# A change to a kernel

A Trainium2 kernel in raw Bass. Each change is traced through the code before it is run; then its result is given, and at the end why.

## The inputs

The reference program's inputs, by name, type and shape:

~~~text
x: float32 [128, 64, 128]
ctx_1024: float32 [128, 64, 128]
L0_xattn_Wk_w: float32 [128, 128]
L0_xattn_Wk_b: float32 [128]
L0_xattn_Wq_w: float32 [128, 128]
L0_xattn_Wq_b: float32 [128]
L0_xattn_Wv_w: float32 [128, 128]
L0_xattn_Wv_b: float32 [128]
L0_xattn_Wo_w: float32 [128, 128]
L0_xattn_Wo_b: float32 [128]
L0_ffn_qweights: int32 [6, 128, 128]
L0_ffn_scales: float32 [6, 128, 8]
L0_ffn_biases: float32 [6, 128]
L0_ffn_lora_a: float32 [6, 32, 128]
L0_ffn_lora_b: float32 [6, 128, 32]
L0_ffn_ln_gamma: float32 [3, 128]
L0_ffn_ln_beta: float32 [3, 128]
~~~

## The kernel

This version passes the check below. Parts that the changes do not touch are left out, as marked.

~~~python
from contextlib import ExitStack
import concourse.bass as bass
from concourse import mybir
F32 = mybir.dt.float32
F16 = mybir.dt.float16
BF16 = mybir.dt.bfloat16
I32 = mybir.dt.int32
ALU = mybir.AluOpType
ACT = mybir.ActivationFunctionType
AX_X = mybir.AxisListType.X
AX_XY = mybir.AxisListType.XY
BATCH, SEQ, D = 128, 64, 128
HEADS = 16
DH = D // HEADS
TOKENS = BATCH * SEQ
P = 128
TILE = P
CHUNK = 512
TPC = CHUNK // TILE
ADJ = 2
BANDS = HEADS // ADJ
NCHUNK = TOKENS // CHUNK
PPC = CHUNK // (2 * SEQ)
GROUPS = 4
SLOTS = HEADS // GROUPS
# ... lines 26 to 28 left out
RANK = 32
# ... lines 30 to 39 left out
BIAS_ROWS = [ROW_BV, ROW_BO, ROW_BL, ROW_BL + 2, ROW_BL + 4]
# ... lines 41 to 51 left out
def build(nc, x, ctx_in, wk, bk, wq, bq, wv, bv, wo, bo, qw, qs, qb, la, lb, gamma, beta, out):
# ... lines 53 to 55 left out
    q_dram = nc.dram_tensor("q_parts", [NCHUNK, P, 2, 2 * CHUNK], F16, kind="Internal").ap()
    k_dram = nc.dram_tensor("k_parts", [NCHUNK, P, 2, CHUNK], F16, kind="Internal").ap()
    with ExitStack() as es:
        def sb(name, shape, dt=F32):
            return es.enter_context(nc.sbuf_tensor(name, shape, dt))
        def ps(name, shape, dt=F32):
            return es.enter_context(nc.psum_tensor(name, shape, dt))
        def sem(name):
            return es.enter_context(nc.semaphore(name))
        ident = sb("ident", [P, P])
# ... lines 66 to 68 left out
        w_in = {k: sb("w_in_" + k, [P, P]) for k in "qkvo"}
# ... lines 70 to 73 left out
        la_in = sb("la_in", [RANK, NLIN, D])
        lb_in = sb("lb_in", [P, NLIN, RANK])
        wq_sum = sb("wq_sum", [P, 1])
# ... lines 77 to 84 stand in the diff
        row_r1 = sb("row_r1", [NROWS, P])
        row_r2 = sb("row_r2", [NROWS, P])
        bias3 = sb("bias3", [P, P], BF16)
# ... lines 88 to 90 left out
        pick_row = sb("pick_row", [P, len(BIAS_ROWS), P], BF16)
# ... lines 92 to 103 left out
        x_all = sb("x_all", [P, NCHUNK, TPC, D])
# ... lines 105 to 112 left out
        parts = [sb(f"parts{i}", [P, 2, 2, CHUNK], F16) for i in range(2)]
        k_stack = [sb(f"k_stack{i}", [P, GROUPS, CHUNK], F16) for i in range(2)]
        q_stack = [sb(f"q_stack{i}", [P, GROUPS, 2, CHUNK], F16) for i in range(2)]
        v_diag = [sb(f"v_diag{i}", [P, PPC * HEADS * 32]) for i in range(2)]
        negmax = [sb(f"negmax{i}", [P, SEQ], BF16) for i in range(2)]
        probs = [sb(f"probs{i}", [P, BANDS, SEQ, ADJ]) for i in range(4)]
        zsum = [sb(f"zsum{i}", [P, SEQ]) for i in range(2)]
        rz = [sb(f"rz{i}", [P, SEQ]) for i in range(4)]
        att_t = [sb(f"att_t{i}", [P, 2, CHUNK // 2]) for i in range(2)]
# ... lines 122 to 127 left out
        x_rs = [sb(f"x_rs{i}", [P, TPC]) for i in range(2)]
        x_nmr = [sb(f"x_nmr{i}", [P, TPC]) for i in range(2)]
        z = [[sb(f"z{v}_{i}", [P, TPC, D]) for i in range(2 if v == 0 else 1)] for v in range(4)]
# ... lines 131 to 138 stand in the diff
                att_ps[:, :], wo_ps[:, :], work0[:, :], work1[:, :]]
        s_wk_load = sem("s_wk_load")
        s_wq_load = sem("s_wq_load")
# ... lines 142 to 146 left out
        s_wperm = sem("s_wperm")
        s_wq = sem("s_wq")
        s_zero = sem("s_zero")
# ... lines 150 to 153 left out
        s_tr = sem("s_tr")
        s_wready = sem("s_wready")
# ... lines 156 to 161 left out
        s_lint_ps = sem("s_lint_ps")
        s_lint = sem("s_lint")
# ... lines 164 to 166 left out
        s_seed = sem("s_seed")
# ... lines 168 to 189 left out
        s_v = sem("s_v")
        s_att_t = sem("s_att_t")
        s_wo = sem("s_wo")
        s_x2 = sem("s_x2")
# ... lines 194 to 219 left out
        def live(c):
            return not isinstance(c, int) or 0 <= c < NCHUNK
        def some(count):
            return not isinstance(count, int) or count > 0
        def band(head):
            return GROUPS * (head // 2 % 2) + head // SLOTS
        def query0(pair, b):
            return 256 * (pair // 2) + SEQ * (pair % 2) + TILE * b
        def early_steps(eng, c, p, step):
            if isinstance(c, int):
                for t, place in EARLY[eng].items():
                    if place == (c, p):
                        step(t, t % 2)
        def input_part(places, c, p, part):
            if isinstance(c, int):
                for t, place in places.items():
                    if place == (c, p):
# ... lines 237 to 242 stand in the diff
            for c in range(2):
                body(c, c % 2, c // 2)
            with eng.Fori(1, 6) as i:
                body(2 * i, 0, i)
                body(2 * i + 1, 1, i)
            for c in range(12, NCHUNK + 2):
                body(c, c % 2, c // 2)
        def steps(eng, body):
            for t in range(FIRST_STEP, 8):
                body(t, t % 2)
            with eng.Fori(4, 7) as i:
                body(2 * i, 0)
                body(2 * i + 1, 1)
# ... lines 256 to 262 stand in the diff
        def half_tiles(u):
            return range(2 * u, 2 * u + 2)
        def half_columns(u):
            return slice(2 * TILE * u, 2 * TILE * (u + 1))
# ... lines 267 to 286 left out
        def _(sp):
            def store_q(k, par):
                sp.wait_ge(s_q_lo, k + 1)
                sp.dma_start(q_dram[k], parts[par][:, 0, :, :].rearrange("f l t -> f (l t)").unsqueeze(1)
                             .broadcast_to([P, 2, 2 * CHUNK])).then_inc(s_q_out, 16)
# ... lines 292 to 294 left out
            def gather_q(k, par):
                sp.wait_ge(s_q_out, 16 * k)
                src = q_dram[k].rearrange("(g s j) a (l t) -> s (j a l) g t", g=GROUPS, s=SLOTS, l=2)
                for s in range(SLOTS):
                    r = ROWS_PER_SLOT * s
                    sp.dma_start(q_stack[par][r:r + ROWS_PER_SLOT, :, s % 2, :], src[s]).then_inc(s_stack[par], 16)
            def gather_k(k, par):
                sp.wait_ge(s_k_out, 16 * (k + 1))
                src = k_dram[k].rearrange("(g r) l t -> (r l) g t", g=GROUPS)
                for a in range(2):
                    sp.dma_start(k_stack[par][a:P:2, :, :], src).then_inc(s_stack[par], 16)
            def store_first_q(u, l, done):
                sp.wait_ge(done, 1)
                dst = q_dram[0].rearrange("f a (l t) -> f a l t", l=2)[:, :, l, half_columns(u)]
                src = parts[0][:, 0, l, half_columns(u)].unsqueeze(1).broadcast_to([P, 2, 2 * TILE])
                sp.dma_start(dst, src).then_inc(h_q_out[u], 16)
            def gather_first_q(u, stack):
                sp.wait_ge(h_q_out[u], 16 * 2)
                src = q_dram[0].rearrange("(g s j) a (l t) -> s (j a l) g t", g=GROUPS, s=SLOTS, l=2)
                for s in range(SLOTS):
                    r = ROWS_PER_SLOT * s
                    sp.dma_start(q_stack[0][r:r + ROWS_PER_SLOT, :, s % 2, half_columns(u)],
                                 src[s][:, :, half_columns(u)]).then_inc(stack, 16)
            def prologue():
                sp.dma_start(x_all[:, 0, :, :], x_t[0]).then_inc(s_xin[0], 16)
                sp.dma_start(w_in["k"][:, :], wk).then_inc(s_wk_load, 16)
                sp.dma_start(ctx_sb[0][:, :, :], ctx_t[0]).then_inc(s_ctxin[0], 16)
                sp.dma_start(w_in["q"][:, :], wq).then_inc(s_wq_load, 16)
                sp.dma_start(x_all[:, 1, :, :], x_t[1]).then_inc(s_xin[1], 16)
                sp.dma_start(ctx_sb[1][:, :, :], ctx_t[1]).then_inc(s_ctxin[1], 16)
                sp.dma_start(x_all[:, 2, :, :], x_t[2]).then_inc(s_xin[2], 16)
                for k, src in (("v", wv), ("o", wo)):
                    sp.dma_start(w_in[k][:, :], src).then_inc(s_vo_load, 16)
# ... lines 328 to 343 left out
                sp.dma_start(x_all[:, 3, :, :], x_t[3]).then_inc(s_xin[3], 16)
# ... lines 345 to 349 left out
            def chunk(c, par, half):
                if live(c + 2):
                    store_q(c + 2, par)
                if live(c + 4):
                    sp.wait_ge(s_ctx_ps, c + 3)
                    sp.dma_start(ctx_sb[par][:, :, :], ctx_t[c + 4]).then_inc(s_ctxin[par], 16)
                    sp.dma_start(x_all[:, c + 4, :, :], x_t[c + 4]).then_inc(s_xnext[par], 16)
# ... lines 357 to 361 left out
            def step(t, par):
                k = t - 7
                if live(k):
                    sp.wait_ge(p_out, k + 1)
                    sp.dma_start(out_t[k], x_all[:, k, :, :]).then_inc(s_store, 16)
# ... lines 367 to 371 left out
            for u in range(2):
                sp.wait_ge(l_out, u + 1)
                sp.dma_start(out_t[NCHUNK - 1][:, 2 * u:2 * u + 2, :],
                             x_all[:, NCHUNK - 1, 2 * u:2 * u + 2, :]).then_inc(s_store, 16)
            sp.wait_ge(s_store, 16 * (NCHUNK + 1))
        @block.gpsimd
        def _(pool):
            nc.gpsimd.memset(ident[:, :], 0.0).then_inc(s_const, 1)
# ... lines 380 to 408 left out
            def prologue():
                first_scale(0)
                pool.wait_ge(s_const, 2)
                nc.gpsimd.tensor_scalar(centre[:, :], ident[:, :], -1.0 / D, None, ALU.add).then_inc(s_const, 1)
# ... lines 413 to 419 left out
            def chunk(c, par, half):
                for p in range(PPC):
                    n = PPC * c + p
                    mc = c - (p == 0)
# ... lines 424 to 508 left out
        def _(dve):
# ... lines 510 to 523 left out
            def centred_query_weights():
                dve.wait_ge(s_wq_load, 16)
                nc.vector.tensor_reduce(wq_sum[:, :], w_in["q"][:, :], AX_X, ALU.add).then_inc(s_wq, 1)
# ... lines 527 to 529 left out
                nc.vector.tensor_scalar(wq_c[:, :], w_in["q"][:, :], 2.0, wq_mean[:, :], ALU.mult,
                                        ALU.add).then_inc(s_wq, 1)
            def identities():
                dve.wait_ge(s_const, 2)
                nc.vector.tensor_copy(ident_bf[:, :], ident[:, :]).then_inc(s_cast, 1)
                nc.vector.tensor_scalar(neg_ident[:, :], ident[:, :], -1.0, None, ALU.mult).then_inc(s_cast, 1)
            def pick_columns():
# ... lines 537 to 543 stand in the diff
                for i, r in enumerate(BIAS_ROWS):
                    nc.vector.tensor_copy(pick_row[:, i, :], pick[:, r:r + 1].broadcast_to([P, P])).then_inc(s_pick, 1)
            def bias_columns():
                dve.wait_ge(s_row_load, 16 * 7)
                nc.vector.tensor_copy(rows_h[:, :].rearrange("p (h j) -> p h j", j=DH),
                                      rows[:, :].rearrange("p (j h) -> p h j", j=DH)).then_inc(s_wperm, 1)
            def row_sums():
                nc.vector.tensor_tensor(row_mean[:, 0:1], ident[0:NROWS, ROW_BL + 2:ROW_BL + 3],
                                        ident[0:NROWS, ROW_BL + 4:ROW_BL + 5], ALU.add)
# ... lines 553 to 563 left out
            def bias_parts():
                dve.wait_ge(s_zero, 1)
                dve.wait_ge(s_rows_c, 3)
                nc.vector.tensor_copy(bias3[0:NROWS, :], rows_c[:, :]).then_inc(s_split, 1)
                dve.wait_ge(s_split, 1)
                nc.vector.tensor_tensor(row_r1[:, :], rows_c[:, :], bias3[0:NROWS, :], ALU.subtract).then_inc(s_split, 1)
                dve.wait_ge(s_split, 2)
                nc.vector.tensor_copy(bias3[32:32 + NROWS, :], row_r1[:, :]).then_inc(s_split, 1)
# ... lines 572 to 575 left out
                dve.wait_ge(s_split, 5)
                nc.vector.tensor_copy(bias3[64:64 + NROWS, :], row_r2[:, :]).then_inc(s_split, 1)
                dve.wait_ge(s_split, 6)
# ... lines 579 to 591 stand in the diff
                    dve.wait_ge(s_rstd, k)
                input_stats_of(k)
                first_variance(k)
            def first_key_parts():
                dve.wait_ge(s_wready, 4)
                dve.wait_ge(s_k_ps, 1)
                nc.vector.tensor_scalar(parts[0][:, 1, 0, :], work1[:, :], cols_h[:, ROW_BK:ROW_BK + 1], None,
                                        ALU.add).then_inc(s_k_hi, 1)
                dve.wait_ge(s_k_rest, 1)
                nc.vector.tensor_scalar(parts[0][:, 1, 1, :], work1[:, :], cols_h[:, ROW_BK:ROW_BK + 1], None,
# ... lines 602 to 617 left out
            def folded_first_bias():
# ... lines 619 to 627 left out
                dve.wait_ge(s_fold, 4)
                nc.vector.tensor_scalar(la_in[:, 0, :], la_in[:, 0, :], la_mean[:, 1:2], None,
                                        ALU.add).then_inc(s_fold, 1)
# ... lines 631 to 636 stand in the diff
                if some(k):
                    dve.wait_ge(p_rs[v], k)
                nc.vector.scalar_tensor_tensor(ag[:, 1, :], st[:, :, 2], EPS * D, st[:, :, 5], ALU.add, ALU.add)
# ... lines 640 to 643 left out
            def input_stats_ahead(t):
                dve.wait_ge(s_x2, t + 1)
# ... lines 646 to 682 left out
            def chunk(c, par, half):
                for p in range(PPC):
                    n = PPC * c + p
                    if live(c):
                        dve.wait_ge(s_scores, n + 1)
                        if some(n - 1):
                            dve.wait_ge(s_shifted, n - 1)
                        nc.vector.tensor_reduce(negmax[p % 2][:, :],
                                                score_ps[p % 2][:, :].rearrange("p (h k) -> p k h", k=SEQ),
                                                AX_X, ALU.max, negate=True).then_inc(s_negmax, 1)
                    if p == moments_slot(c) and live(c + 3):
                        if not isinstance(c, int) or c + 3 >= 4:
                            dve.wait_ge(s_xnext[1 - par], 16 * (half + par))
                        else:
# ... lines 697 to 702 stand in the diff
                        q = (p - 1) % 2
                        dve.wait_ge(s_exp, m + 1)
                        nc.vector.tensor_reduce(zsum[q][:, :], probs[(p - 1) % 4][:, :, :, :].rearrange("p u k s -> p k u s"),
# ... lines 706 to 721 stand in the diff
                    if isinstance(c, int) and (c, p) == (NCHUNK + 1, 3):
                        step_sums(4, 0)
            def input_stats(k):
                for i in range(TPC):
                    ins = nc.vector.bn_stats(st2[1][:, i, :], x_all[:, k, i, :])
                return ins
            def layer_stats(v, lo, src):
                for i in range(TPC):
                    ins = nc.vector.bn_stats(st2[v][:, lo + i, :], src[:, TILE * i:TILE * (i + 1)])
                return ins
            def third_step():
                dve.wait_ge(s_x2, AHEAD + 1)
# ... lines 734 to 745 left out
            def step_stats(t, par):
                if isinstance(t, int) and t <= FIRST_STEP:
                    dve.wait_ge(s_x2, t + 1 if t < FIRST_STEP else NCHUNK)
# ... lines 749 to 778 left out
            def last_steps():
# ... lines 780 to 813 left out
                for u in range(2):
                    dve.wait_ge(l_c[3], u + 1)
                    nc.vector.tensor_tensor(x_all[:, 15, 2 * u:2 * u + 2, :],
                                            by_token(bank[(4, 2)[u]])[:, 2 * u:2 * u + 2, :],
                                            x_all[:, 15, 2 * u:2 * u + 2, :], ALU.add).then_inc(l_out, 1)
# ... lines 819 to 823 left out
        def _(act):
            def transposed(k, source, count):
                act.wait_ge(s_tr, count)
                nc.scalar.activation(w_t[k][:, :].rearrange("p (h j) -> p h j", j=DH),
                                     source[:, 0:P].rearrange("p (j h) -> p h j", j=DH), ACT.Copy).then_inc(s_wready, 1)
            def first_layer_seeds():
                act.wait_ge(s_seed_ps, 1)
# ... lines 831 to 837 stand in the diff
                act.wait_ge(s_lint_ps, turned)
                nc.scalar.activation(lin_t[:, i, :], turned_bank(i), ACT.Copy).then_inc(s_lint, 1)
            def late_layers():
                act.wait_ge(s_lint_ps, 4)
                nc.scalar.activation(lin_t[:, 3:6:2, :], bank[0][:, 0:2 * P].rearrange("p (l d) -> p l d", l=2),
                                     ACT.Copy).then_inc(s_lint, 1)
            def normalised_input(k):
                act.wait_ge(s_rstd, k + 1)
                if some(k):
                    act.wait_ge(s_xln_ps, k)
                for t in range(TPC):
                    ins = nc.scalar.activation(xln[:, t, :], x_all[:, k, t, :], ACT.Copy, scale=half_rstd[:, t:t + 1])
                ins.then_inc(s_xln, 1)
            def context_columns(k, par):
                act.wait_ge(s_ctx_ps, k + 1)
                if some(k - 1):
                    act.wait_ge(s_v_ps, k - 1)
                nc.scalar.activation(ctx_tr[par][:, :], work1[:, :], ACT.Copy).then_inc(s_ctx_t, 1)
            def input_columns(k):
# ... lines 857 to 859 left out
                nc.scalar.activation(xln_t[:, :], work0[:, :], ACT.Copy).then_inc(s_xln_t, 1)
            def q_high(k, par):
# ... lines 862 to 865 left out
                elif some(k - 2):
# ... lines 867 to 873 left out
            def k_high(k, par):
                act.wait_ge(s_k_ps, k + 1)
                if some(k - 1):
                    act.wait_ge(s_k_out, 16 * (k - 1))
                nc.scalar.activation(parts[par][:, 1, 0, :], work1[:, :], ACT.Identity,
                                     bias=cols_h[:, ROW_BK:ROW_BK + 1]).then_inc(s_k_hi, 1)
            def k_low(k, par):
                act.wait_ge(s_k_rest, k + 1)
# ... lines 882 to 893 stand in the diff
                act.dma_start(rows[ROW_BL:ROW_BL + NLIN, :], qb).then_inc(s_row_load, 16)
                act.dma_start(rows[ROW_GAMMA:ROW_GAMMA + NBLK, :], gamma).then_inc(s_row_load, 16)
                act.dma_start(rows[ROW_BETA:ROW_BETA + NBLK, :], beta).then_inc(s_row_load, 16)
            def bias_columns():
                act.wait_ge(s_tr, 3)
                nc.scalar.activation(cols[:, :], bank[3][:, 0:NROWS], ACT.Copy).then_inc(s_wready, 1)
                nc.scalar.activation(cols_h[:, :], bank[3][:, NROWS:2 * NROWS], ACT.Copy).then_inc(s_wready, 1)
            def first_input(u, done):
                for t in (2 * u, 2 * u + 1):
                    ins = nc.scalar.activation(xln[:, t, :], x_all[:, 0, t, :], ACT.Copy, scale=half_rstd[:, t:t + 1])
                ins.then_inc(done, 1)
            def first_columns(u, src, ready, done):
                act.wait_ge(ready, 1)
                nc.scalar.activation(xln_t[:, half_columns(u)], src[:, half_columns(u)], ACT.Copy).then_inc(done, 1)
            def first_q_part(u, l, src, ready, done):
                act.wait_ge(ready, 1)
                nc.scalar.activation(parts[0][:, 0, l, half_columns(u)], src[:, half_columns(u)], ACT.Identity,
                                     bias=cols_h[:, ROW_BQ:ROW_BQ + 1]).then_inc(done, 1)
            def gather_first_k():
                act.wait_ge(s_k_out, 16)
                src = k_dram[0].rearrange("(g r) l t -> (r l) g t", g=GROUPS)
                for a in range(2):
                    act.dma_start(k_stack[0][a:P:2, :, :], src).then_inc(h_k_stack, 16)
            def prologue():
# ... lines 918 to 923 left out
                first_columns(0, wo_ps, h_xln_ps, h_xln_t)
                bias_columns()
                first_input(1, s_xln)
                act.wait_ge(s_wready, 4)
                nc.scalar.activation(neg_last[:, :], cols[:, ROW_BL + 5:ROW_BL + 6].broadcast_to([P, P]), ACT.Copy,
                                     scale=-1.0).then_inc(s_neg_last, 1)
                first_q_part(0, 0, wo_ps, h_q_ps, h_q_hi)
                first_columns(1, work0, s_xln_ps, s_xln_t)
                first_q_part(0, 1, wo_ps, h_q_rest, h_q_lo)
# ... lines 933 to 936 left out
                context_columns(1, 1)
                gather_first_k()
# ... lines 939 to 946 stand in the diff
                normalised_input(2)
            def chunk(c, par, half):
                def exponentials(p):
                    n = PPC * c + p
                    act.wait_ge(s_shifted, n + 1)
                    if some(n - 3):
                        act.wait_ge(s_pv, n - 3)
                    nc.scalar.activation(probs[p][:, :, :, :],
                                         score_ps[p % 2][:, :].rearrange("p (u s k) -> p u k s", s=ADJ, k=SEQ),
# ... lines 956 to 959 left out
                    input_columns(2)
                    context_columns(2, 0)
# ... lines 962 to 969 stand in the diff
                    input_part(X_SCALED[u], c, 0, lambda t, u=u: input_scaled(t, u))
                early_steps("ACT", c, 0, step)
                if live(c):
                    exponentials(1)
                if live(c + 2):
# ... lines 975 to 980 stand in the diff
                    act.wait_ge(s_vzero, 2)
                    value_blocks(0, 0, wo_ps)
                for u in range(2):
                    input_part(X_SCALED[u], c, 1, lambda t, u=u: input_scaled(t, u))
                early_steps("ACT", c, 1, step)
                if live(c - 1):
# ... lines 987 to 993 stand in the diff
                if live(c):
# ... lines 995 to 1002 stand in the diff
                early_steps("ACT", c, 2, step)
                if live(c):
                    exponentials(3)
                if isinstance(c, int) and c == NCHUNK - 1:
# ... lines 1007 to 1009 left out
                if live(c + 1):
                    act.wait_ge(s_v_ps, c + 2)
# ... lines 1012 to 1017 stand in the diff
                if isinstance(c, int) and c == NCHUNK - 1:
                    third_step()
            def input_scaled(t, u):
# ... lines 1021 to 1023 left out
                for i in half_tiles(u):
                    ins = nc.scalar.activation(z[0][t % 2][:, i, :], x_all[:, t, i, :], ACT.Identity,
# ... lines 1026 to 1028 left out
            def normalise(v, k, lo, count, src):
                act.wait_ge(p_rs[v], count)
                if some(k):
                    act.wait_ge(p_zt[v], k)
                for t in range(TPC):
                    ins = nc.scalar.activation(z[v][0][:, t, :], src[:, TILE * t:TILE * (t + 1)], ACT.Copy,
# ... lines 1035 to 1052 left out
            def third_step():
                gelu(1, 0, transpose_bank(1, 3, 1))
                act.wait_ge(s_seed, 1)
                act.wait_ge(s_exp, PPC * NCHUNK)
                nc.scalar.activation(by_token(bank[1]), seed_rows(2), ACT.Copy).then_inc(p_seed2, 1)
                turned_input(2, 0, turned_input_bank(3))
            def step(t, par):
# ... lines 1060 to 1064 left out
                if live(t - 5):
                    if isinstance(t, int) and t == FIRST_STEP:
                        act.wait_ge(s_lint, 4)
                    if live(t - 6):
                        act.wait_ge(p_z[3], t - 5)
                    nc.scalar.activation(by_token(bank[0]), seed_rows(3), ACT.Copy).then_inc(p_seed3, 1)
                if live(t - 4):
                    normalise(2, t - 4, 0, t - 3, bank[1])
                if live(t - 3):
                    act.wait_ge(p_z[2], t - 3)
                    nc.scalar.activation(by_token(bank[1]), seed_rows(2), ACT.Copy).then_inc(p_seed2, 1)
# ... lines 1076 to 1079 left out
            def last_steps():
# ... lines 1081 to 1084 left out
                def half_seed(u):
                    nc.scalar.activation(last_first_layer(u).rearrange("p (t d) -> p t d", t=2),
                                         seed[:, 1, :].unsqueeze(1).broadcast_to([P, 2, P]), ACT.Copy).then_inc(l_seed3, 1)
# ... lines 1088 to 1100 left out
                for t in range(2):
                    ins = nc.scalar.activation(z[2][0][:, t, :], last_first_layer(0)[:, TILE * t:TILE * (t + 1)], ACT.Copy,
# ... lines 1103 to 1116 left out
        def _(pe):
            def value_weights():
                pe.wait_ge(s_vo_load, 16 * 2)
# ... lines 1120 to 1132 stand in the diff
                for i in range(NLIN):
                    dst = bank[i // 4][0:RANK, P * (i % 4):P * (i % 4 + 1)]
                    if i % 2 == 0:
                        nc.tensor.matmul(dst, lb_in[:, i, :], centre[:, :], start=True, stop=True)
                    else:
                        ins = nc.tensor.transpose(dst, lb_in[:, i, :], ident[:, :])
                ins.then_inc(s_lbt_ps, 2)
            def turned_layer(i, opens=False):
                if i % 2 == 0:
                    nc.tensor.matmul(turned_bank(i), w_deq[:, i, :], centre[:, :], start=opens, stop=False,
                                     skip_group_check=True)
                else:
                    nc.tensor.matmul(turned_bank(i), w_deq[:, i, :], ident[:, :], is_transpose=True, start=opens,
                                     stop=False, skip_group_check=True)
                return nc.tensor.matmul(turned_bank(i), la_in[:, i, :], lb_t[:, i, :], start=False, stop=True,
                                        skip_group_check=True)
            def first_turned_layer():
                pe.wait_ge(s_deq, 2)
# ... lines 1151 to 1158 stand in the diff
                turned_layer(0, opens=True).then_inc(s_lint_ps, 1)
            def last_turned_layers():
                pe.wait_ge(s_exp, PPC * NCHUNK - 1)
                turned_layer(3, opens=True)
                nc.tensor.matmul(bank[0][:, 2 * P:4 * P], ident_bf[:, :], pick_row[:, 0:2, :], start=False, stop=True,
                                 skip_group_check=True)
                turned_layer(5).then_inc(s_lint_ps, 1)
            def bias_rows(dst, which, head_major=False):
                src = (bias3_h if head_major else bias3)[:, :]
                src = src.unsqueeze(1).broadcast_to([P, TPC, P])
                nc.tensor.matmul(dst, pick_row[:, which, :], src, start=True, stop=False, skip_group_check=True)
            def first_layer_rows():
                pe.wait_ge(s_neg_last, 1)
                pe.wait_ge(s_lint, 2)
                for v in range(2):
                    nc.tensor.matmul(wo_ps[:, P * (2 + v):P * (3 + v)], pick_row[:, 3 + v, :], bias3[:, :], start=v == 0,
# ... lines 1175 to 1186 stand in the diff
                        q0, k0 = query0(mp, b), TILE * mp + SEQ * b
                        for r in range(2):
                            half_rows = slice(64 * r, 64 * (r + 1))
                            c0 = CHUNK * r + 2 * SEQ * grp
                            ins = nc.tensor.matmul(
                                score_ps[mp % 2][SEQ * b:SEQ * (b + 1), c0:c0 + 2 * SEQ],
                                k_stack[mb][half_rows, grp, k0:k0 + SEQ],
                                q_stack[mb][half_rows, grp, :, q0:q0 + SEQ],
                                start=grp == 0, stop=False, skip_group_check=True,
                                tile_position=(64 * r, SEQ * b))
                ins.then_inc(s_scores, 1)
            def transpose_context(par):
                dst = work1[:, :].rearrange("p (u v b k) -> p u b v k", u=2, v=2, b=2)
                for t in range(TPC):
                    ins = nc.tensor.transpose(dst[:, t // 2, t % 2], ctx_sb[par][:, t, :], ident[:, :])
# ... lines 1202 to 1206 left out
            def project_q(k):
                pe.wait_ge(s_xln_t, k + 1)
                nc.tensor.matmul(work0[:, :], w_t["q"][:, :], xln_t[:, :], start=True, stop=False,
                                 skip_group_check=True).then_inc(s_q_ps, 1)
            def project_k(k, par):
                pe.wait_ge(s_ctx_t, k + 1)
                nc.tensor.matmul(work1[:, :], w_t["k"][:, :], ctx_tr[par][:, :], start=True, stop=False,
                                 skip_group_check=True).then_inc(s_k_ps, 1)
# ... lines 1215 to 1220 left out
            def q_remainder(k, par):
                pe.wait_ge(s_q_hi, k + 1)
                nc.tensor.matmul(work0[:, :], neg_ident[:, :], parts[par][:, 0, 0, :], start=False, stop=True,
                                 skip_group_check=True).then_inc(s_q_rest, 1)
            def k_remainder(k, par):
                pe.wait_ge(s_k_hi, k + 1)
                nc.tensor.matmul(work1[:, :], neg_ident[:, :], parts[par][:, 1, 0, :], start=False, stop=True,
                                 skip_group_check=True).then_inc(s_k_rest, 1)
# ... lines 1229 to 1236 left out
            def first_q(u, dst, ready, done):
                pe.wait_ge(ready, 1)
                nc.tensor.matmul(dst[:, half_columns(u)], w_t["q"][:, :], xln_t[:, half_columns(u)], start=True,
                                 stop=False, skip_group_check=True).then_inc(done, 1)
            def first_q_remainder(u, dst, ready, done):
                pe.wait_ge(ready, 1)
                nc.tensor.matmul(dst[:, half_columns(u)], neg_ident[:, :], parts[0][:, 0, 0, half_columns(u)], start=False,
                                 stop=True, skip_group_check=True).then_inc(done, 1)
            def prologue():
# ... lines 1246 to 1248 left out
                nc.tensor.transpose(bank[1][:, 0:P], w_in["k"][:, :], ident[:, :]).then_inc(s_tr, 1)
# ... lines 1250 to 1254 left out
                nc.tensor.transpose(bank[0][:, 0:P], wq_c[:, :], ident[:, :]).then_inc(s_tr, 1)
                keep_awake(2)
                first_transposes(0, wo_ps, h_xln, h_xln_ps)
                pe.wait_ge(s_wperm, 1)
                nc.tensor.transpose(bank[3][:, 0:NROWS], rows[:, :], ident[0:NROWS, 0:NROWS])
                nc.tensor.transpose(bank[3][:, NROWS:2 * NROWS], rows_h[:, :],
                                    ident[0:NROWS, 0:NROWS]).then_inc(s_tr, 1)
                pe.wait_ge(s_wready, 1)
                project_k(0, 0)
                pe.wait_ge(s_wready, 2)
# ... lines 1265 to 1284 left out
                turned_layer(2).then_inc(s_lint_ps, 1)
                q_remainder(1, 1)
                pe.wait_ge(h_k_stack, 16 * 2)
                pe.wait_ge(h_stack, 16 * SLOTS)
                scores(0, 0)
                pe.wait_ge(s_wready, 6)
            def chunk(c, par, half):
                for p in range(PPC):
                    n = PPC * c + p
                    mc, mp = (c, p + 1) if p < 3 else (c + 1, 0)
                    if live(mc):
                        m = n + 1
                        mb = par if p < 3 else 1 - par
                        if mp == 0:
                            mh = half if par == 0 else half + 1
                            pe.wait_ge(s_stack[mb], 16 * (STACK_DMAS * (mh + 1) - (2 if mb == 0 else 0)))
                        elif isinstance(m, int) and m == 2:
                            pe.wait_ge(s_stack[0], 16 * SLOTS)
# ... lines 1303 to 1312 left out
                    if live(c):
                        pe.wait_ge(s_negmax, n + 1)
                        for o in range(2):
                            ins = nc.tensor.matmul(score_ps[p % 2][:, CHUNK * o:CHUNK * (o + 1)], ident_bf[:, :],
                                                   negmax[p % 2][:, :].unsqueeze(1).broadcast_to([P, 8, SEQ]),
                                                   start=False, stop=True, skip_group_check=True)
# ... lines 1319 to 1327 left out
                    if p == 3 and live(c + 1):
                        if live(c + 2):
                            pe.wait_ge(s_q_lo, c + 3)
                        else:
                            pe.wait_ge(s_v, c + 1)
                        project_v(1 - par)
# ... lines 1334 to 1355 stand in the diff
                        mb = par if p >= 2 else 1 - par
                        pe.wait_ge(s_probs, m + 1)
                        if mp == 0:
                            pe.wait_ge(s_v, mc + 1)
# ... lines 1360 to 1379 stand in the diff
                        pe.wait_ge(s_xln, c + 3)
                        if isinstance(c, int) and c == 0:
                            pe.wait_ge(s_q_lo, 2)
                        else:
                            pe.wait_ge(s_v, c + 1)
# ... lines 1385 to 1389 left out
                    if isinstance(c, int) and (c, p) == (NCHUNK - 2, 0):
                        input_layer()
                    early_steps("PE", c, p, step)
                    if isinstance(c, int) and (c, p) == (NCHUNK - 1, 3):
                        third_step_closes()
                    if isinstance(c, int) and (c, p) == (NCHUNK, 2):
# ... lines 1396 to 1403 left out
            def first_layer(v, hk, dst):
                for t in range(TPC):
                    ins = nc.tensor.matmul(dst[:, TILE * t:TILE * (t + 1)], hk[:, TILE * t:TILE * (t + 1)],
                                           lin_t[:, 2 * v - 2, :], start=v == 1 and t == 0, stop=True,
                                           skip_group_check=True)
                ins.then_inc(p_y[v], 1)
            def second_layer(k, dst):
                pe.wait_ge(p_g[1], k + 1)
                nc.tensor.matmul(dst, lin_t[:, 1, :], g[0][:, :], start=True, stop=True).then_inc(p_c[1], 1)
            def third_step_opens():
# ... lines 1414 to 1416 left out
                pe.wait_ge(s_exp, PPC * NCHUNK)
# ... lines 1418 to 1430 left out
            def step(t, par):
                if isinstance(t, int):
                    if t == 1:
                        pe.wait_ge(s_lint, 3)
                    elif t == 2:
                        pe.wait_ge(s_v, NCHUNK)
                    elif t == FIRST_STEP:
                        pe.wait_ge(s_x2, NCHUNK)
                        pe.wait_ge(s_lint, 4)
# ... lines 1440 to 1486 left out
            def last_steps():
# ... lines 1488 to 1491 left out
                def residual_rows(k, dst, tiles):
                    for i in tiles:
                        nc.tensor.matmul(dst[:, TILE * i:TILE * (i + 1)], h[2][k % 2][:, TILE * i:TILE * (i + 1)],
                                         ident[:, :], is_transpose=True, start=i == tiles[0], stop=False,
                                         skip_group_check=True)
# ... lines 1497 to 1566 left out
~~~

## The check

Each version is built for the chip and then run in the instruction-level simulator with its race detector on. The run must end, and the outputs must be finite and agree with the reference within bounds. A version can fail by a data race, a semaphore race, a deadlock, NaN or inf, wrong values, a read of memory that it has not written, or a refusal by the build. The simulator fills memory that was never written with NaN and refuses most reads of bytes that still belong to an earlier tile. The race detector takes semaphore waits and drains, with what follows from them, as order. Queue order serves between TensorE's matmuls and transposes, except in the row-tile case below; on another engine it does not order a compute instruction's write after an earlier compute instruction's read, whatever the distance. It also counts as data races, when nothing orders them, two engines on one PSUM bank and 32-partition quadrant, reads included; two matmuls from different row tiles of one tiling mode into one bank and quadrant; and two Pool instructions in which different Q7 cores both read or both write the same 16 partitions, the cores being counted from each operand's start partition. A wait on an engine's compute instruction covers its earlier compute instructions. Most reads of SBUF or PSUM bytes last written under another tensor's name are refused, padding included.

## Change 1, to the kernel above

~~~diff
--- before.py
+++ after.py
@@ -77,8 +77,8 @@
         wq_mean = sb("wq_mean", [P, 1])
         wq_c = sb("wq_c", [P, P])
         w_t = {k: sb("w_t_" + k, [P, P]) for k in "qkv"}
-        wo_split = sb("wo_split", [P, 2, 2, P])
-        wo_t = sb("wo_t", [P, 2, 2, P])
+        wo_heads = sb("wo_heads", [P, P])
+        wo_t = sb("wo_t", [P, P])
         cols = sb("cols", [P, NROWS])
         cols_h = sb("cols_h", [P, NROWS])
         row_mid = sb("row_mid", [NROWS, P], BF16)
@@ -131,8 +131,8 @@
         h = [[sb(f"h{v}_{i}", [P, CHUNK]) for i in range(2)] for v in range(3)]
         g = [sb(f"g{i}", [P, CHUNK]) for i in range(3)]
         score_ps = [ps(f"score_ps{i}", [P, HEADS * SEQ]) for i in range(2)]
-        att_ps = ps("att_ps", [P, CHUNK])
-        wo_ps = ps("wo_ps", [P, CHUNK])
+        pair_ps = ps("pair_ps", [P, 2 * CHUNK])
+        att_ps, wo_ps = pair_ps[:, 0:CHUNK], pair_ps[:, CHUNK:]
         work0 = ps("work0", [P, CHUNK])
         work1 = ps("work1", [P, CHUNK])
         bank = [score_ps[0][:, 0:CHUNK], score_ps[0][:, CHUNK:], score_ps[1][:, 0:CHUNK], score_ps[1][:, CHUNK:],
@@ -237,6 +237,12 @@
                         part(t)
         def moments_slot(c):
             return 2 if isinstance(c, int) and c == 0 else 1
+        def attention_columns(b, mp):
+            c0 = CHUNK * b + SEQ * mp
+            return slice(c0, c0 + SEQ)
+        def projected_tile(t):
+            c0 = CHUNK * (t % 2) + 2 * TILE + TILE * (t // 2)
+            return pair_ps[:, c0:c0 + TILE]
         def later(t):
             return not isinstance(t, int) or AHEAD <= t < NCHUNK
         def chunks(eng, body):
@@ -256,7 +262,7 @@
             for t in range(14, NCHUNK + STAGES - 4):
                 body(t, t % 2)
         def turned_bank(i):
-            home, place = {1: (att_ps, 1), 2: (att_ps, 2), 4: (wo_ps, 0), 0: (work1, 0), 3: (bank[0], 0), 5: (bank[0], 1)}[i]
+            home, place = {1: (att_ps, 1), 2: (att_ps, 2), 4: (att_ps, 3), 0: (work1, 0), 3: (bank[0], 0), 5: (bank[0], 1)}[i]
             return home[:, P * place:P * (place + 1)]
         def last_first_layer(u):
             return (bank[1], bank[7])[u][:, 0:2 * TILE]
@@ -537,7 +543,6 @@
                 dve.wait_ge(s_const, 2)
                 nc.vector.tensor_tensor(pick_a[:, :], ident[:, 0:NROWS], ident[:, 32:32 + NROWS], ALU.add).then_inc(s_pick, 1)
                 nc.vector.memset(bias3[:, :], 0.0).then_inc(s_zero, 1)
-                nc.vector.memset(wo_split[:, :, :, :], 0.0).then_inc(s_zero, 1)
                 dve.wait_ge(s_pick, 1)
                 nc.vector.tensor_tensor(pick[:, :], pick_a[:, :], ident[:, 64:64 + NROWS], ALU.add).then_inc(s_pick, 1)
                 dve.wait_ge(s_pick, 2)
@@ -579,13 +584,9 @@
                 nc.vector.tensor_copy(bias3_h[:, :].rearrange("p (h j) -> p h j", j=DH),
                                       bias3[:, :].rearrange("p (j h) -> p h j", j=DH)).then_inc(s_split, 1)
             def output_weights():
-                dve.wait_ge(s_zero, 2)
                 dve.wait_ge(s_vo_load, 16 * 2)
-                wo_cols = w_in["o"][:, :].rearrange("p (j o u) -> p o u j", o=2, u=8)
-                for o in range(2):
-                    for b in range(2):
-                        dst = wo_split[:, o, b, :].rearrange("p (u b j) -> p b u j", u=8, b=2)
-                        nc.vector.tensor_copy(dst[:, b], wo_cols[:, o]).then_inc(s_wperm, 1)
+                nc.vector.tensor_copy(wo_heads[:, :].rearrange("p (h j) -> p h j", j=DH),
+                                      w_in["o"][:, :].rearrange("p (j h) -> p h j", j=DH)).then_inc(s_wperm, 1)
             def next_input(k):
                 dve.wait_ge(s_xin[k], 16)
                 if some(k):
@@ -631,6 +632,11 @@
                 dve.wait_ge(s_fold, 5)
                 nc.vector.tensor_scalar(w_deq[:, 0, :], w_deq[:, 0, :], fold[:, 2:3], None,
                                         ALU.add).then_inc(s_fold, 1)
+            def add_attention(k):
+                dve.wait_ge(s_wo, k + 1)
+                added = pair_ps[:, :].rearrange("p (b w u d) -> p w u b d", b=2, w=2, u=2)[:, 1]
+                x_k = x_all[:, k, :, :].rearrange("p (u b) d -> p u b d", b=2)
+                nc.vector.tensor_tensor(x_k, added, x_k, ALU.add).then_inc(s_x2, 1)
             def combine_layer(v, k):
                 st, ag = st2[v], ag2[v]
                 dve.wait_ge(p_bn[v], k + 1)
@@ -697,6 +703,8 @@
                             dve.wait_ge(s_xin[3], 16)
                         dve.wait_ge(s_rstd, c + 3)
                         input_stats_of(c + 3)
+                    if p == 1 and live(c - 2) and not (isinstance(c, int) and c == NCHUNK):
+                        add_attention(c - 2)
                     mc = c - (p == 0)
                     if live(mc):
                         m = n - 1
@@ -706,16 +714,12 @@
                                                 AX_XY, ALU.add).then_inc(s_zsum, 1)
                         dve.wait_ge(s_zsum, m + 1)
                         nc.vector.reciprocal(rz[(p - 1) % 4][:, :], zsum[q][:, :]).then_inc(s_rz, 1)
-                    if p == 3 and live(c - 2):
-                        dve.wait_ge(s_wo, c - 1)
-                        nc.vector.tensor_tensor(x_all[:, c - 2, :, :],
-                                                wo_ps[:, :].rearrange("p (t d) -> p t d", t=TPC),
-                                                x_all[:, c - 2, :, :], ALU.add).then_inc(s_x2, 1)
                     if isinstance(c, int) and (c, p) == (1, 0):
                         dve.wait_ge(s_res, 1)
                     input_part(X_STATS, c, p, input_stats_ahead)
                     early_steps("DVE", c, p, step)
                     if isinstance(c, int) and (c, p) == (NCHUNK, 0):
+                        add_attention(c - 2)
                         third_step()
                     if isinstance(c, int) and (c, p) == (NCHUNK, 3):
                         step_stats(4, 0)
@@ -831,7 +835,7 @@
                 nc.scalar.activation(seed[:, :, :].rearrange("p v d -> p (v d)"), wo_ps[:, 2 * P:4 * P],
                                      ACT.Copy).then_inc(s_seed, 1)
             def early_layers():
-                act.wait_ge(s_lint_ps, 1)
+                act.wait_ge(s_lint_ps, 2)
                 nc.scalar.activation(lin_t[:, 1:3, :].rearrange("p l d -> p (l d)"), att_ps[:, P:3 * P],
                                      ACT.Copy).then_inc(s_lint, 1)
             def one_layer(i, turned):
@@ -882,12 +886,9 @@
                 nc.scalar.activation(parts[par][:, 1, 1, :], work1[:, :], ACT.Identity,
                                      bias=cols_h[:, ROW_BK:ROW_BK + 1]).then_inc(s_k_lo, 1)
             def value_blocks(k, par, src=work0):
-                for b in range(2):
-                    dst = v_diag[par][SEQ * b:SEQ * (b + 1), :].rearrange("p (u a e) -> p u a e", a=4, e=16)
-                    ins = nc.scalar.activation(
-                        dst[:, :, 0:4:3, DH * b:DH * (b + 1)],
-                        src[SEQ * b:SEQ * (b + 1), :].rearrange("p (u s j) -> p u s j", s=2, j=DH), ACT.Copy)
-                ins.then_inc(s_v, 1)
+                dst = v_diag[par][:, :].rearrange("p (u a j) -> p u a j", a=16, j=DH)[:, :, 0:16:5, :]
+                nc.scalar.activation(dst, src[:, :].rearrange("p (u s j) -> p u s j", s=SLOTS, j=DH),
+                                     ACT.Copy).then_inc(s_v, 1)
             def bias_loads():
                 for r, src in ((ROW_BQ, bq), (ROW_BK, bk), (ROW_BV, bv), (ROW_BO, bo)):
                     act.dma_start(rows[r:r + 1, :], src.rearrange("(a n) -> a n", a=1)).then_inc(s_row_load, 16)
@@ -939,8 +940,7 @@
                 input_columns(1)
                 k_high(1, 1)
                 act.wait_ge(s_tr, 5)
-                nc.scalar.activation(wo_t[:, :, :, :].rearrange("p o b n -> p (o b n)"), bank[3],
-                                     ACT.Copy).then_inc(s_wready, 1)
+                nc.scalar.activation(wo_t[:, :], bank[3][:, 0:P], ACT.Copy).then_inc(s_wready, 1)
                 q_high(1, 1)
                 k_low(1, 1)
                 q_low(1, 1)
@@ -962,8 +962,6 @@
                 elif live(c + 2):
                     context_columns(c + 2, par)
                     input_columns(c + 2)
-                if isinstance(c, int) and c == 1:
-                    first_layer_seeds()
                 if isinstance(c, int) and c == NCHUNK - 2:
                     one_layer(0, 3)
                 for u in range(2):
@@ -975,6 +973,7 @@
                     q_high(c + 2, par)
                     if isinstance(c, int) and c == 0:
                         early_layers()
+                        one_layer(4, 2)
                     q_low(c + 2, par)
                 if isinstance(c, int) and c == 0:
                     act.wait_ge(s_v_ps, 1)
@@ -987,7 +986,8 @@
                     act.wait_ge(s_pv, PPC * c)
                     if some(c - 2):
                         act.wait_ge(s_wo, c - 2)
-                    nc.scalar.activation(att_t[1 - par][:, :, :].rearrange("p o t -> p (o t)"), att_ps[:, :],
+                    nc.scalar.activation(att_t[1 - par][:, :, :],
+                                         pair_ps[:, :].rearrange("p (b w t) -> p b w t", b=2, w=2)[:, :, 0, :],
                                          ACT.Copy).then_inc(s_att_t, 1)
                 if isinstance(c, int) and c == NCHUNK:
                     normalise(1, 1, TPC, 2, first_layer_bank(1, 3, 1))
@@ -995,8 +995,6 @@
                     exponentials(2)
                 if live(c + 2):
                     k_high(c + 2, par)
-                    if isinstance(c, int) and c == 0:
-                        one_layer(4, 2)
                     k_low(c + 2, par)
                 for u in range(2):
                     input_part(X_SCALED[u], c, 2, lambda t, u=u: input_scaled(t, u))
@@ -1012,6 +1010,8 @@
                     if live(c - 1):
                         act.wait_ge(s_pv, PPC * c)
                     value_blocks(c + 1, 1 - par)
+                if isinstance(c, int) and c == 0:
+                    first_layer_seeds()
                 for u in range(2):
                     input_part(X_SCALED[u], c, 3, lambda t, u=u: input_scaled(t, u))
                 early_steps("ACT", c, 3, step)
@@ -1120,13 +1120,9 @@
                 pe.wait_ge(h_q_lo, 1)
                 nc.tensor.transpose(bank[5][:, 0:P], w_in["v"][:, :], ident[:, :]).then_inc(s_tr, 1)
             def output_weights():
-                pe.wait_ge(s_wperm, 5)
+                pe.wait_ge(s_wperm, 2)
                 pe.wait_ge(s_wready, 4)
-                for o in range(2):
-                    for b in range(2):
-                        ins = nc.tensor.transpose(bank[3][:, P * (2 * o + b):P * (2 * o + b + 1)],
-                                                  wo_split[:, o, b, :], ident[:, :])
-                ins.then_inc(s_tr, 1)
+                nc.tensor.transpose(bank[3][:, 0:P], wo_heads[:, :], ident[:, :]).then_inc(s_tr, 1)
             def low_rank_columns():
                 pe.wait_ge(s_fload, 16 * 4)
                 pe.wait_ge(s_const, 5)
@@ -1151,8 +1147,7 @@
                 pe.wait_ge(s_lbt, 1)
                 turned_layer(1, opens=True)
             def next_turned_layer():
-                pe.wait_ge(s_v, 1)
-                turned_layer(4, opens=True).then_inc(s_lint_ps, 1)
+                turned_layer(4).then_inc(s_lint_ps, 1)
             def input_layer():
                 pe.wait_ge(s_fold, 7)
                 pe.wait_ge(s_k_lo, NCHUNK)
@@ -1175,12 +1170,12 @@
                                      stop=v == 0, skip_group_check=True)
                 nc.tensor.matmul(wo_ps[:, 3 * P:4 * P], neg_last[:, :], lin_t[:, 4, :], start=False, stop=True,
                                  skip_group_check=True).then_inc(s_seed_ps, 1)
-            def project_out(t, att):
+            def project_out(t, att, opens=False):
                 b, u = t % 2, t // 2
-                for o in range(2):
-                    ins = nc.tensor.matmul(wo_ps[:, TILE * t:TILE * (t + 1)], att[:, o, TILE * u:TILE * (u + 1)],
-                                           wo_t[:, o, b, :], start=False, stop=o == 1, skip_group_check=True)
-                return ins
+                nc.tensor.matmul(projected_tile(t), pick_row[:, 1, :], bias3[:, :], start=opens, stop=False,
+                                 skip_group_check=True)
+                return nc.tensor.matmul(projected_tile(t), att[:, b, TILE * u:TILE * (u + 1)], wo_t[:, :], start=False,
+                                        stop=True, skip_group_check=True)
             def scores(mp, mb):
                 for grp in range(GROUPS):
                     for b in range(2):
@@ -1334,22 +1329,12 @@
                     if isinstance(c, int) and (c, p) == (NCHUNK - 1, 3):
                         third_step_opens()
                     if p == 3 and live(c - 1):
-                        pe.wait_ge(s_att_t, c)
-                        if some(c - 1):
-                            pe.wait_ge(s_x2, c - 1)
+                        if isinstance(c, int) and c == NCHUNK:
+                            pe.wait_ge(s_att_t, c)
+                            project_out(0, att_t[1 - par], opens=True)
                         else:
-                            pe.wait_ge(s_seed, 1)
-                        bias_rows(wo_ps[:, :], 1)
-                        project_out(0, att_t[1 - par])
-                    if isinstance(c, int) and c == NCHUNK:
-                        if p == 0:
-                            for t in range(1, TPC):
-                                ins = project_out(t, att_t[par])
-                            ins.then_inc(s_wo, 1)
-                    elif p < 3 and live(c - 2):
-                        ins = project_out(p + 1, att_t[par])
-                        if p == 2:
-                            ins.then_inc(s_wo, 1)
+                            for t in (1, 2):
+                                project_out(t, att_t[1 - par])
                     mc, mp = (c, p - 2) if p >= 2 else (c - 1, p + 2)
                     if live(mc):
                         m = n - 2
@@ -1360,20 +1345,33 @@
                             if some(mc):
                                 pe.wait_ge(s_att_t, mc)
                             else:
-                                pe.wait_ge(s_lint, 1)
-                        for o in range(2):
-                            for s in range(2):
-                                for grp in range(4):
-                                    hd = 8 * o + 2 * grp + s
-                                    v0 = 32 * (HEADS * mp + hd)
-                                    c0 = 256 * o + SEQ * mp
+                                pe.wait_ge(s_lint, 2)
+                        elif mp == 2 and isinstance(mc, int) and mc == 0:
+                            pe.wait_ge(s_seed, 1)
+                        elif mp == 3 and some(mc):
+                            pe.wait_ge(s_x2, mc)
+                        pe.nop(nofuse=True)
+                        for s in range(SLOTS):
+                            for grp in range(GROUPS):
+                                hd = SLOTS * grp + s
+                                v0 = 32 * (HEADS * mp + hd)
+                                for b in range(2):
+                                    rows_b = slice(SEQ * b, SEQ * (b + 1))
                                     ins = nc.tensor.matmul(
-                                        att_ps[32 * grp:32 * (grp + 1), c0:c0 + SEQ], v_diag[mb][:, v0:v0 + 32],
-                                        probs[mp][:, band(hd), :, hd % ADJ], start=(mp == 0 and o == 0 and s == 0),
-                                        stop=False, skip_group_check=True, tile_position=(0, 32 * grp))
+                                        pair_ps[32 * grp:32 * (grp + 1), attention_columns(b, mp)],
+                                        v_diag[mb][rows_b, v0:v0 + 32], probs[mp][rows_b, band(hd), :, hd % ADJ],
+                                        start=mp == 0 and s == 0, stop=False, skip_group_check=True,
+                                        tile_position=(SEQ * b, 32 * grp))
                         ins.then_inc(s_pv, 1)
-                    if isinstance(c, int) and (c, p) == (0, 2):
+                    if isinstance(c, int) and (c, p) == (0, 1):
                         next_turned_layer()
+                    if p == 2 and live(c - 1) and not (isinstance(c, int) and c == NCHUNK):
+                        project_out(0, att_t[1 - par])
+                    if p == 0 and live(c - 2):
+                        if isinstance(c, int) and c > NCHUNK:
+                            project_out(1, att_t[par], opens=True)
+                            project_out(2, att_t[par])
+                        project_out(3, att_t[par]).then_inc(s_wo, 1)
                     if isinstance(c, int) and (c, p) == (0, 3):
                         first_layer_rows()
                     if p == 0 and live(c + 2):
~~~

### Trace

**Step 1. Hunks in order.**
- `wo_split`, `wo_t` [P,2,2,P] become `wo_heads`, `wo_t` [P,P].
- `att_ps`, `wo_ps` become halves of `pair_ps` [P,1024], two banks.
- New `attention_columns`, `projected_tile`.
- `turned_bank(4)` moves from `wo_ps` to `att_ps` place 3.
- The `wo_split` memset and its `s_zero` go; `output_weights` makes one copy, `s_wperm` 2.
- `add_attention` runs at p==1, or at (16,0) before `third_step`.
- `early_layers` waits for `s_lint_ps` 2, then `one_layer(4, 2)`; `first_layer_seeds` moves to the end of chunk 0.
- `value_blocks`, the `att_t` copy and the `wo_t` copy are reshaped.
- PE: one output transpose, `next_turned_layer` at (0,1), new `project_out`, PV on row tiles, new waits.

**Step 2. Index layout.** Does the diagonal still match? `v_diag` viewed with a=16, j=8 gives u=16 blocks of 128 columns. `0:16:5` picks a=0,5,10,15, so slot s sits at column 32s+8s. Head hd=4grp+s reads 32 columns at 32*(16mp+hd), with its values at offset 8s. The output partition is 32grp+8s+j = 8hd+j, head-major. `wo_heads` permutes (j h) to (h j), and its transpose has rows (h j). These agree. The work0 source is (mp h j), 4·16·8=512, also in agreement.

**Step 3. Tokens.** `query0` places pair mp, batch b in tile 2(mp//2)+b at 64(mp%2). `att_t[:, b, 128u:...]` holds pairs 2u and 2u+1, hence t=2u+b, as `b, u = t % 2, t // 2` says. `projected_tile(t)` is bank b, column 256+128u. `add_attention` views b stride 512, w=1 offset 256, u stride 128; `x_k` is (u b) d. Each tile meets its own rows. One PSUM input, three free dims, fp32: legal for VectorE.

**Step 4. PSUM space and row tiles.** Banks: 2+2 for scores, 2 for the pair, 2 for work0/work1, eight in all. PV uses row tile 64b and writes bank b only, so two row tiles never meet in one bank and quadrant. `project_out` uses the full array, another mode, at disjoint columns. `s_pv` sits on the last matmul; the Trainium skill's page "TensorE: Matmul & The Clock Gate" says matmuls complete in program order, so it also covers row tile 0.

**Step 5. The written bits.** Could one group's start damage another? "PSUM — Partial Sum Buffer" has a start clear the whole bank on the quadrants written, bits only. For chunk c, PV mp=0 starts with s=0 on each (grp, b), clearing both banks over all four quadrants. The later s=1..3 accumulate. `project_out(0)` of chunk c-1 follows that PV at p=2: its bias matmul overwrites at clear bits, and the attention matmul adds. Tiles 1 and 2 come at (c,3), tile 3 at (c+1,0), all before the next start at (c+1,2). Columns 64mp for mp=1..3 are clear until their own s=0.

**Step 6. Chunk 0 exceptions.** `first_layer_rows` at (0,3) starts in bank 1 after PV(0,1). Those sums are finished and their data stay; PV(0,2) begins on clear bits. PV(0,2) waits for `s_seed` 1, so ACT has read columns 256:512. PV(0,0) waits for `s_v` 1 (ACT has read `wo_ps`) and `s_lint` 2 (ACT has read `att_ps`). `turned_layer(4)` has no start; `turned_layer(1, opens=True)` cleared that bank on all partitions, so place 3 is clear, given no unseen write there.

**Step 7. Early waits.** `s_lint_ps` is 1 after turned layer 2 and 2 at PE (0,1). ACT asks for 2 after `exponentials(1)` and `q_high(2)`. PE (0,1) needs `s_negmax` 2, which DVE gives. A wait on k_high at PE (0,1) would already have deadlocked in the old order, because k_high follows `exponentials(2)`. Lines 1319 to 1327 are left out. The dropped `s_v` 1 wait guarded `wo_ps`, no longer the target; `w_deq` readiness rests on `s_deq` 2, whose writer is not printed. The `s_lint` totals, 2 then 3 then 4, keep their meanings.

**Step 8. Steady state, c=5.** PE (5,0): PV(4,2), then `project_out(3)` of chunk 3, making `s_wo` 4. DVE (5,1): waits for 4, reads both banks, `s_x2` 4. PE (5,1): PV(4,3) waits for `s_x2` 4, then `s_pv` reaches 20. ACT waits for 20 and copies columns 0:256 of both banks, `s_att_t` 5. PE (5,2): PV(5,0) waits for `s_att_t` 5. So DVE, ACT and PE reach the pair in turn. PV(4,3) needs DVE past its moments block, whose `s_rstd` 8 precedes the `s_xln` 8 that PE met at (5,0); no cycle shows. `att_t` reuse waits for `s_wo` c-2=3, chunk 2 projected.

**Step 9. The tail.** (16,0): tile 3 of chunk 14, `s_wo` 15; DVE adds it at (16,0), `s_x2` 15. PV(15,3) at (16,1) waits for 15. ACT copies, `s_att_t` 16. (16,3): tile 0 of chunk 15 opens bank 0 after waiting for 16. (17,0): tile 1 opens bank 1, tile 2 enters bank 0 at clear bits, tile 3 makes `s_wo` 16. `att_t[1]` is the slot ACT wrote. DVE adds at (17,1), `s_x2` 16.
Can the add block `third_step`? It would if `third_step_closes` at PE (15,3) needed DVE's `third_step`; both bodies are left out, as are the early steps' banks. No printed line shows such a cycle or a use of banks 4 and 5 there.

**Step 10. Removed blocks.** `s_zero` ends at 1, and the printed remaining wait asks 1. `s_wperm` is 1 from `bias_columns` plus 1, and PE waits for 2. `s_wready` keeps one increment for `wo_t`; the transpose writes bank[3] 0:P and ACT reads the same bytes. `pick_row[:, 1, :]` is ROW_BO; `first_layer_rows` already reads `bias3` and `pick_row` at (0,3), before the first `project_out`.

**Step 11. Weighing.** No printed line yields a fault. The riskiest new access is DVE's read of both pair banks beside PE's PV; `pe.wait_ge(s_x2, mc)` closes it, and `s_pv` then orders ACT. The residual risk lies in the unseen third-step waits. The forecast is that the version passes.

Verdict before the run: it passes the check (chance of passing: 75 in 100).

### Result

The version passed the check. It also gave the right result on a Trainium2 chip.

## Why change 1 passed

A near version failed with a data race:

~~~text
PsumBankConflict: PSUM bank conflict (core 0): DVE READ(pair_ps) and the earlier PE WRITE(pair_ps) both use PSUM bank 4, partitions 0-31, and nothing orders them: the earlier instruction is PE instruction #504 and engine DVE is only synchronized with PE instructions through #479.
Prior Instruction I-3522 :  PE Matmult out=[dt.float32@pair_ps_set+128:[[1024, 32], [1, 64]]] in=[dt.float32@probs2_set+513:[[1024, 64], [2, 64]], dt.float32@v_diag1_set+1120:[[2048, 64], [1, 32]]] start_tensor_calc=False stop_tensor_calc=False tile_size=(64, 32) tile_position=(0, 0) 
[cut]
~~~

From that version to this one:

~~~diff
--- before.py
+++ after.py
@@ -1336,9 +1336,4 @@
                             for t in (1, 2):
                                 project_out(t, att_t[1 - par])
-                    if p == 0 and live(c - 2):
-                        if isinstance(c, int) and c > NCHUNK:
-                            project_out(1, att_t[par], opens=True)
-                            project_out(2, att_t[par])
-                        project_out(3, att_t[par]).then_inc(s_wo, 1)
                     mc, mp = (c, p - 2) if p >= 2 else (c - 1, p + 2)
                     if live(mc):
@@ -1373,4 +1368,9 @@
                     if p == 2 and live(c - 1) and not (isinstance(c, int) and c == NCHUNK):
                         project_out(0, att_t[1 - par])
+                    if p == 0 and live(c - 2):
+                        if isinstance(c, int) and c > NCHUNK:
+                            project_out(1, att_t[par], opens=True)
+                            project_out(2, att_t[par])
+                        project_out(3, att_t[par]).then_inc(s_wo, 1)
                     if isinstance(c, int) and (c, p) == (0, 3):
                         first_layer_rows()
~~~

`add_attention` is the weak place. It waits only for `s_wo`, then VectorE reads both banks of `pair_ps`, while PE also writes attention products to those banks. The code keeps them apart on two sides. At p == 0, `project_out(3, att_t[par]).then_inc(s_wo, 1)` stands after the attention matmuls of mp = 2, so the wait covers them. The next ones, mp = 3, come only after `pe.wait_ge(s_x2, mc)`.

The near version issued `project_out(3)` before the mp = 2 matmuls. Its message names that pair: a DVE read of `pair_ps`, and a PE write at `pair_ps_set+128` with `probs2`, which is column 64·2, so mp = 2. DVE was ordered only through PE #479. Offset 1120 = 32·35 in `v_diag1` is head 3, the 25th matmul of its group (s = 3, grp = 0, b = 0), and #504 is the 25th PE instruction after #479. If the `pe.nop` before the group is not numbered, that puts #479 likely at the last matmul of `project_out(3)`.

The deciding rule, in the message and the Trainium skill's PSUM page, is per bank and 32-partition quadrant, so disjoint columns do not help.

The trace in hindsight. Step 8 decided it: "PV(4,2), then `project_out(3)` of chunk 3, making `s_wo` 4", then the add, then PV(4,3) behind `s_x2` 4. Recounted, those values hold. Step 11 names only `pe.wait_ge(s_x2, mc)`, which holds back mp = 3; the near version's printed diff leaves that wait alone and it still raced, so the issue order in step 8 is the other half. Steps 6, 7 and 9 rested partly on left-out lines: unseen writes in place 3, the writer behind `s_deq`, and the third-step bodies. The passing run settles those doubts for the simulator, and the right result on the chip agrees.

To carry over. When one engine reads a whole PSUM bank that TensorE keeps filling, check both sides: the semaphore it waits on must be incremented after the last earlier matmul into that bank, and the next matmul there must wait for the read.
